# A change to a kernel

A Trainium2 kernel in raw Bass. Each change is traced through the code before it is run; then its result is given, and at the end why.

## The inputs

From the reference program:

~~~python
kernel_name = 'mk_prb_d1_jaxref_r4_f2e13b'
~~~

The reference program's inputs, by name, type and shape:

~~~text
L0_attn_x: float32 [16, 512, 256]
L0_attn_w_qkv: float32 [768, 256]
L0_attn_w_out: float32 [256, 256]
L0_ffn_wqkv: float32 [2, 256, 1536]
L0_ffn_q_scale: float32 [2, 64]
L0_ffn_k_scale: float32 [2, 64]
L0_ffn_wo: float32 [2, 512, 256]
L0_ffn_ln_g: float32 [2, 256]
L0_ffn_ln_b: float32 [2, 256]
L0_ffn_w1: float32 [2, 256, 1364]
L0_ffn_b1: float32 [2, 1364]
L0_ffn_w2: float32 [2, 682, 256]
L0_ffn_b2: float32 [2, 256]
~~~

## The kernel

This version passes the check below. Parts that the changes do not touch are left out, as marked.

~~~python
from contextlib import ExitStack
import numpy as np
import concourse.bass as bass
from concourse import mybir
ALU = mybir.AluOpType
ACT = mybir.ActivationFunctionType
AX = mybir.AxisListType
F32, F16, BF16, I32 = mybir.dt.float32, mybir.dt.float16, mybir.dt.bfloat16, mybir.dt.int32
P = 128
WSCALE = 1024.0
KBOOST = 32.0
EPS = 1e-5
# ... lines 13 to 18 left out
    def up(self, I, n=1):
        self.seen[I.id] = self.seen.get(I.id, 0) + n
        return self.sem, n
    def at(self, I, n):
        return self.sem, I.b * self.per + (n + 1)
    def now(self, I):
        return self.at(I, self.seen[I.id])
    def before(self, I, k):
        return self.sem, (I.b - (k - 1)) * self.per + 1
# ... lines 28 to 30 left out
class Section:
    def __init__(self, name, steps, loop=None):
        self.name, self.steps, self.loop = name, steps, loop
# ... lines 34 to 36 left out
        self.tile, fills, frees = {}, dict.fromkeys(slots, 0), dict.fromkeys(slots, 0)
# ... lines 38 to 42 left out
            last_step = {(step[1].id, key): n for n, step in enumerate(sec.steps["PE"]) for key, _, _ in tiles_of(step)}
# ... lines 44 to 66 left out
def woven(order, **streams):
    found = {}
    for engine in ENGINES:
        found[engine] = []
        for word in (order if isinstance(order, str) else order[engine]).split():
            stream, step = word.split(".")
            kind, *r = step.split(",")
            if stream in streams:
                found[engine].append((kind, streams[stream], *[int(v) for v in r]))
    return found
def joined(*parts):
    return {engine: [step for part in parts for step in part[engine]] for engine in ENGINES}
# ... lines 79 to 112 left out
    def run(self, steps, layer=None):
        for sec in self.ph.sections:
            if sec.loop:
                with self.eng.Fori(sec.loop[0], sec.loop[1]) as i:
                    self.body(sec, steps, i, layer)
            else:
                self.body(sec, steps, None, layer)
    def body(self, sec, steps, i, layer):
        self.sec, self.i, self.layer = sec, i, layer
# ... lines 122 to 138 left out
    def is_full(self, *key):
        s, fills, _, _ = self.ph.plan.tile[(self.sec.name, self.I.id) + key]
        return At((self.ph.full[s], self._count(s, fills, 0) + 2), fills)
    def is_free(self, *key):
        s, _, frees, _ = self.ph.plan.tile[(self.sec.name, self.I.id) + key]
        return At((self.ph.free[s], self._count(s, frees, 1) + 1), frees)
    def is_drained(self, *key):
        s, _, frees, n_free = self.ph.plan.tile[(self.sec.name, self.I.id) + key]
        return At((self.ph.free[s], self._count(s, frees + n_free, 1) + 1), frees + n_free)
    def wait(self, a, b):
        if a[0] is b[0]:
            self.eng.wait_ge(*max(a, b, key=lambda at: at.count))
        else:
            self.eng.wait_ge(*a)
            self.eng.wait_ge(*b)
    def fills(self, *key):
        return self.ph.full[self.slot(*key)], 1
    def frees(self, *key):
        return self.ph.free[self.slot(*key)], 1
    def slot(self, *key):
        return self.ph.plan.tile[(self.sec.name, self.I.id) + key][0]
# ... lines 160 to 167 left out
    half = Dh // 2
# ... lines 169 to 197 left out
def full_attention_phase(nc, counts, x, w_qkv, w_out, out, attn_res):
    B, T, D = x.shape
    NT, NC = T // P, D // P
    H = 16
    DH = D // H
    HG = 4
    NG = H // HG
    VW = P // HG
# ... lines 206 to 209 left out
    S = P // 2
# ... lines 211 to 213 left out
    last = B - 1
    order = {
        "PE": """T.M2,3,0,0 T.M2,3,0,1 T.M2,3,1,0 T.M2,3,1,1 T.MV,3,0,0 T.MV,3,0,1 B.M1,0,0 B.M1,0,1 T.MV,3,1,0 T.MV,3,1,1 T.M2,3,2,0
               B.M1,1,0 T.M2,3,2,1 B.M1,1,1 B.M1,2,0 T.MV,3,2,0 T.MV,3,2,1 T.M2,3,3,0 T.M2,3,3,1 B.M1,2,1 T.MV,3,3,0 B.M1,3,0
               T.MV,3,3,1 B.M1,3,1 B.M1,4,0 B.M1,4,1 T.MO,3 T.MT B.MM,0 B.M1,5,0 B.M1,5,1 T.MP B.M2,0,0,0 B.M1,6,0 B.M2,0,0,1
               B.M1,6,1 B.MV,0,0,0 B.M1,7,0 B.MV,0,0,1 B.M2,0,1,0 B.M1,7,1 B.M2,0,1,1 B.M1,8,0 B.M1,8,1 B.MM,1 B.M2,0,2,0 B.M2,0,2,1
               B.MV,0,1,0 B.MV,0,1,1 B.M2,0,3,0 B.M2,0,3,1 B.MV,0,2,0 B.MV,0,2,1 B.M2,1,0,0 B.M2,1,0,1 B.MV,0,3,0 B.MV,0,3,1
# ... lines 221 to 239 left out
    def a(name, par, add, first=False):
        return Inst(name, par, add, first)
    sections = [
# ... lines 243 to 245 left out
        Section("pairs", joined(woven(order, B=a("B_even", 0, lambda i: i * 2), T=a("T_odd", 1, lambda i: i * 2 - 1),
                                      A=a("A_odd", 1, lambda i: i * 2 + 1)),
                                woven(order, B=a("B_odd", 1, lambda i: i * 2 + 1), T=a("T_even", 0, lambda i: i * 2),
                                      A=a("A_even", 0, lambda i: i * 2 + 2))), loop=(1, B // 2 - 1)),
        Section("end", joined(woven(order, B=a("B_14", 0, lambda i: last - 1), T=a("T_13", 1, lambda i: last - 2),
                                    A=a("A_15", 1, lambda i: last)),
# ... lines 252 to 269 left out
    with ExitStack() as ctx:
        def sb(name, shape, dt):
            return ctx.enter_context(nc.sbuf_tensor("m_" + name, shape, dt))
        ph = Phase(nc, ctx, "m", counts, pools, sections, tiles_of)
        psum = {s: ctx.enter_context(nc.psum_tensor("m_" + s, [P, 1024], F32)) for s in pools["pair"]}
        psum |= {s: ctx.enter_context(nc.psum_tensor("m_" + s, [P, 512], F32)) for s in pools["acc"]}
        wq_h, wq_l = sb("wq_h", [P, NC, 3 * D], F16), sb("wq_l", [P, NC, 3 * D], F16)
# ... lines 277 to 283 left out
        xT_h, xT_l = sb("xT_h", [P, NC, T], F16), sb("xT_l", [P, NC, T], F16)
        rc, rs = [[sb(f"{n}{r}", [P, 2, T], F32) for r in range(2)] for n in ("rc", "rs")]
        hi, lo = [[sb(f"{n}{r}", [P, 2, T], F16) for r in range(2)] for n in ("hi", "lo")]
        QT, KT = [[sb(f"{n}{p}", [P, NP2, T], F16) for p in range(2)] for n in ("QT", "KT")]
        vm = [sb(f"vm{p}", [P, NT, H, VW], F32) for p in range(2)]
        negm, mT = sb("negm", [P, NT, NG, 2, HG // 2], F16), sb("mT", [HG, T], F16)
# ... lines 290 to 292 left out
        oT_h, oT_l = sb("oT_h", [P, NC, T], F16), sb("oT_l", [P, NC, T], F16)
# ... lines 294 to 302 left out
        mrow_done, oT_h_ready = ph.new_signal("mrow_done"), ph.new_signal("oT_h_ready")
# ... lines 304 to 307 left out
        sp_held = ctx.enter_context(nc.semaphore("m_sp_held"))
# ... lines 309 to 315 left out
        def _(pe):
# ... lines 317 to 321 left out
            def xt(I):
# ... lines 323 to 329 left out
            def pq(I, i):
                w.wait(w.is_drained("XT"), w.is_free("PQ", i))
                for half in range(2):
                    n0 = i * D + half * P
# ... lines 334 to 338 left out
            def pv(I):
# ... lines 340 to 355 left out
            def mmax(I, g):
                w.wait(w.is_drained("M1", (g + 1) * HG - 1, NT // 2 - 1), w.is_free("MM", g))
                ps = psum[w.slot("MM", g)][:, :].bitcast(F16)
# ... lines 359 to 403 left out
        def _(act):
# ... lines 405 to 412 left out
            def xt(I):
# ... lines 414 to 416 left out
            def pv(I):
# ... lines 418 to 452 left out
        def _(dve):
# ... lines 454 to 492 left out
            def xt(I):
                dve.wait_ge(*xT_h_ready.at(I, 1))
                dve.tensor_tensor(xT_l[:].rearrange("p c t -> p (c t)"), psum[w.slot("XT")][:, :],
                                  xT_h[:].rearrange("p c t -> p (c t)"), ALU.subtract)\
                    .then_inc(*w.frees("XT"))
            def pq(I, i):
# ... lines 499 to 501 left out
                ps = psum[w.slot("PQ", i)][:, :].rearrange("p (s t) -> p s t", s=2)
# ... lines 503 to 509 left out
            def mo(I, g):
                dve.wait_ge(*w.is_full("MO", g))
                ps = psum[w.slot("MO", g)][:, 0:T].rearrange("p (a v) -> p a v", v=VW)
# ... lines 513 to 546 left out
        def _(sp):
            hold = lambda at: stop(sp, at, sp_held)
# ... lines 549 to 556 left out
            def stack(I, k):
                i, pair = divmod(k, 4)
                dst, order_ = ((QT, (hi, lo, hi)), (KT, (hi, hi, lo)))[i]
                e, half = divmod(pair, 2)
# ... lines 561 to 564 left out
            def lx(I):
# ... lines 566 to 585 left out
def layers_phase(nc, counts, wqkv, q_scale, k_scale, wo, ln_g, ln_b, w1, b1, w2, b2, out, attn_res):
    B, T, D = out.shape
    L = wqkv.shape[0]
    NT, NC = T // P, D // P
    W = P
    INNER = wo.shape[1]
    H = 8
    DH = INNER // H
    NP_ = H // 2
    HID = w2.shape[1]
    NF = -(-HID // P)
    TAIL = HID - (NF - 1) * P
    NK = 2 * (NT - 1) * W + W
    G32 = 32
    HALF = P // 2
    base_cos, base_sin = xpos_tables(T, DH, W, 8.0)
    cos_d = nc.inline_tensor(base_cos, name="xpos_cos").ap()
    sin_d = nc.inline_tensor(base_sin, name="xpos_sin").ap()
    last_only = np.zeros((L, 1), np.float32)
# ... lines 605 to 633 stand in the diff
    def tiles_of(step):
        kind, I, *r = step
# ... lines 636 to 644 stand in the diff
            "RD": lambda: [(("RD", *r), "pair", 1)],
            "RX": lambda: [(("RX", *r), "pair", 1)],
            "WO": lambda: [(("WO",), "pair", 1 if r[0] == 0 else None)],
            "XH": lambda: [(("XH",), "pair", 1)],
            "W1": lambda: [(("W1", *r), "pair", 1)],
            "W2": lambda: [(("W2",), "pair", 1 if r[0] == 0 else None)],
        }.get(kind, lambda: [])()
    with ExitStack() as ctx:
        def sb(name, shape, dt):
            return ctx.enter_context(nc.sbuf_tensor("f_" + name, shape, dt))
        ph = Phase(nc, ctx, "f", counts, pools, sections, tiles_of, outer=L, slow={"QK": 2.5})
        psum = {s: ctx.enter_context(nc.psum_tensor("f_" + s, [P, 1024], F32)) for s in pools["pair"]}
        wq_h, wq_l = sb("wq_h", [P, NC, 3 * INNER], F16), sb("wq_l", [P, NC, 3 * INNER], F16)
# ... lines 658 to 664 left out
        ident, identb, identf = sb("ident", [P, P], F16), sb("identb", [P, P], BF16), sb("identf", [P, P], F32)
        masks, mask0, sel = sb("masks", [P, 2, P], BF16), sb("mask0", [P, 2, P], BF16), sb("sel", [P, H, P], BF16)
        ones = sb("ones", [P, 32], F32)
        zeros = sb("zeros", [P, P], BF16)
        xs = sb("xs", [P, NT, D], F32)
        xT_h, xT_l = sb("xT_h", [P, NC, T + 2], F16), sb("xT_l", [P, NC, T + 2], F16)
# ... lines 671 to 687 stand in the diff
        var, rstd, tmp = sb("var", [P, NT], F32), sb("rstd", [P, NT], F32), sb("tmp", [P, NT], F32)
        xh = sb("xh", [P, NT, D], F32)
# ... lines 690 to 703 stand in the diff
        wq_loaded, w1_loaded, wo_loaded, tables_loaded = S("wq_loaded"), S("w1_loaded"), S("wo_loaded"), S("tables_loaded")
        w_hi, w_lo, w1_scaled, tables_done = S("w_hi"), S("w_lo"), S("w1_scaled"), S("tables_done")
        x_loaded, xT_h_ready, sq_ready, rn_link = S("x_loaded"), S("xT_h_ready"), S("sq_ready"), S("rn_link")
# ... lines 707 to 713 stand in the diff
        q_lo_ready, hs_ready, masked = S("q_lo_ready"), S("hs_ready"), S("masked")
        xT_ready, xhT_ready, xr_loaded = S("xT_ready"), S("xhT_ready"), S("xr_loaded")
        sp_held = ctx.enter_context(nc.semaphore("f_sp_held"))
# ... lines 717 to 721 left out
        def q_hi(r):
            return qst[r][:].rearrange("p h (s d) -> p (h s) d", s=2).rearrange("p (c x) d -> p c x d", x=4)[:, :, 0::3, :]
        def q_lo(r):
            return qst[r][:].rearrange("p h (s d) -> p (h s) d", s=2).rearrange("p (c x) d -> p c x d", x=4)[:, :, 1:3, :]
# ... lines 726 to 734 left out
        def _(pe):
# ... lines 736 to 738 left out
            def weight_bias(I):
# ... lines 740 to 747 left out
                mm.then_inc(*w.fills("WB"))
                pe.wait_ge(*w_lo.at(K, 4))
                pe.wait_ge(*tables_done.at(K, 4))
            def to_columns(key, src, ready):
                pe.wait_ge(*ready)
                pe.wait_ge(*w.is_free(key))
                for c in range(NC):
                    for t in range(NT):
                        mm = pe.transpose(psum[w.slot(key)][:, c * T + t * P:c * T + (t + 1) * P],
                                          src[:, t, c * P:(c + 1) * P], identf[:])
                mm.then_inc(*w.fills(key))
            def xt(I):
# ... lines 760 to 795 stand in the diff
                ps = psum[w.slot("LM")][:, :].bitcast(BF16)
                for t in range(NT):
                    mm = pe.transpose(ps[:, t * P:(t + 1) * P], negm4[:, t].rearrange("p g h -> p (g h)"), identb[:])
                mm.then_inc(*w.fills("LM"))
            def l2(I, hp):
                w.wait(w.is_drained("LM"), w.is_free("L2", 2 * hp))
                pe.wait_ge(*w.is_free("L2", 2 * hp + 1))
# ... lines 803 to 815 left out
                for j in range(NT):
                    for e in range(2):
                        half = slice(e * HALF, (e + 1) * HALF)
                        mm = pe.matmul(dst(e, j), KL[half, hp, j * W:(j + 1) * W], QT[half, 2 * hp + e, q(j)], start=False, stop=True,
                                       skip_group_check=True)
                        if j == NT - 1:
                            mm.then_inc(*w.fills("L2", 2 * hp + e))
            def pv(I, hp):
                pe.wait_ge(*masked.at(I, 2 * (2 * hp + 2)))
                pe.wait_ge(*w.is_free("PV", hp))
                ps = psum[w.slot("PV", hp)]
# ... lines 827 to 832 left out
                for i in range(2):
                    pe.matmul(ps[i * DH + 32:i * DH + 64, T:T + W], zeros[:, 0:32], zeros[:, :], start=True, stop=False,
                              skip_group_check=True)
                for j0 in range(0, NT, 2):
                    for i in range(2):
                        for j in (j0, j0 + 1):
                            n = min(2 * W, T - j * W)
                            r0 = i * DH + 32 * (j % 2)
                            mm = pe.matmul(ps[r0:r0 + 32, T + j * W:T + j * W + n], ones[:],
                                           Pl[(2 * hp + i) % 4][:, 2 * j * W:2 * j * W + n], start=(j == 0), stop=(j >= NT - 2),
                                           skip_group_check=True)
                mm.then_inc(*w.fills("PV", hp))
            def rd(I, hp):
# ... lines 846 to 849 left out
            def rx(I, hp):
# ... lines 851 to 856 left out
            def to_rows(key, tiles, cs, n_k, parts, w_h, w_l):
                for t in tiles:
                    for c in cs:
                        for k, (a_, b_) in enumerate(((parts[0], w_h), (parts[0], w_l), (parts[1], w_h))):
                            mm = pe.matmul(psum[w.slot(key)][:, t * D:(t + 1) * D], a_[:, c, t * P:(t + 1) * P], b_[:, c, :],
                                           start=(c == 0 and k == 0 and t % 2 == 0), stop=(c == n_k - 1 and k == 2),
                                           skip_group_check=True)
                return mm
            def wo_(I, c):
# ... lines 866 to 871 left out
            def xh_(I):
                to_columns("XH", xh, xh_ready.at(I, 1))
            def w1_(I, f):
                pe.wait_ge(*xhT_ready.at(I, 1))
                pe.wait_ge(*w.is_free("W1", f))
                for g in range(2):
                    for c in range(NC):
                        for k, (a_, b_) in enumerate(((w1_h, xhT_h), (w1_l, xhT_h), (w1_h, xhT_l))):
                            mm = pe.matmul(psum[w.slot("W1", f)][0:rows(f), g * T:(g + 1) * T], a_[:, c, hidden(g, f)], b_[:, c, :],
                                           start=(c == 0 and k == 0), stop=(c == NC - 1 and k == 2))
                mm.then_inc(*w.fills("W1", f))
            def w2_(I, part):
                if part == 0:
                    pe.wait_ge(*w.is_free("W2"))
                pe.wait_ge(*hl_ready.at(I, NF * (part + 1) // 3))
                mm = to_rows("W2", range(NT), range(NF * part // 3, NF * (part + 1) // 3), NF, (hT_h, hT_l), w2_h, w2_l)
# ... lines 888 to 895 stand in the diff
            act.wait_ge(const_done, N_CONST)
            def weight_hi(I):
                K = layer_inst(w.layer)
                act.wait_ge(*wq_loaded.at(K, wq_loaded.per))
                act.activation(wq_h[:], st_q, ACT.Copy, scale=WSCALE).then_inc(*w_hi.up(K))
                act.wait_ge(*wo_loaded.at(K, wo_loaded.per))
                act.activation(wo_h[:], st_o, ACT.Copy, scale=WSCALE).then_inc(*w_hi.up(K))
                act.activation(w2_h[:, 0:NF - 1, :], st_2[:, 0:NF - 1, :], ACT.Copy, scale=WSCALE)
                act.activation(w2_h[0:TAIL, NF - 1, :], st_2[0:TAIL, NF - 1, :], ACT.Copy, scale=WSCALE).then_inc(*w_hi.up(K))
                act.wait_ge(*w1_scaled.at(K, NC))
                act.activation(w1_h[:], st_1, ACT.Copy).then_inc(*w_hi.up(K))
# ... lines 907 to 912 stand in the diff
            def qk(I, t):
                act.wait_ge(*w.is_full("QK", t))
# ... lines 915 to 933 stand in the diff
                               psum[w.slot("STb", t)][:, :].bitcast(F16)[:, 0:NP_ * P].rearrange("p (h t) -> p h t", h=NP_),
                               ACT.Copy).then_inc(*w.frees("STb", t))
            def lm(I):
                act.wait_ge(*w.is_full("LM"))
                act.activation(mT[:], psum[w.slot("LM")][:, :].bitcast(BF16)[:, 0:T], ACT.Copy).then_inc(*w.frees("LM"))
            def l2(I, hp):
                if hp >= 2:
                    act.wait_ge(*w.is_full("PV", hp - 2))
                for h in (2 * hp, 2 * hp + 1):
                    act.wait_ge(*w.is_full("L2", h))
# ... lines 944 to 949 stand in the diff
            def rd(I, hp):
                act.wait_ge(*rden_ready.at(I, hp + 1))
# ... lines 952 to 958 stand in the diff
            def w1_(I, f):
                n = rows(f)
                act.wait_ge(*w.is_full("W1", f))
                act.activation(G[f % 2][0:n, :], psum[w.slot("W1", f)][0:n, T:2 * T], ACT.Gelu, bias=bias[0:n, 1, f:f + 1],
                               scale=1 / WSCALE).then_inc(*g_ready.up(I))
            def h1(I, f):
                n = rows(f)
                act.wait_ge(*w.is_drained("W1", f))
                act.activation(hT_h[0:n, f, :], hp_[f % 2][0:n, :], ACT.Copy, scale=1 / WSCALE).then_inc(*hh_ready.up(I))
# ... lines 968 to 974 stand in the diff
            w = Walk(ph, dve, "DVE", B)
            dve.memset(mT[:], 0.0).then_inc(const_done, 1)
            dve.memset(negm4[:].rearrange("p t g h -> p (t g h)"), 0.0).then_inc(const_done, 1)
            dve.memset(ones[:], 1.0).then_inc(const_done, 1)
            dve.memset(zeros[:], 0.0).then_inc(const_done, 1)
            dve.memset(x1s[:].rearrange("p t d -> p (t d)"), 0.0).then_inc(const_done, 1)
            for m in (xT_h, xT_l):
# ... lines 982 to 987 stand in the diff
            def weights(I):
                K = layer_inst(w.layer)
                dve.wait_ge(*w_hi.at(K, 1))
                dve.scalar_tensor_tensor(wq_l[:], st_q, WSCALE, wq_h[:], ALU.mult, ALU.subtract).then_inc(*w_lo.up(K))
                dve.wait_ge(*w_hi.at(K, 2))
                dve.scalar_tensor_tensor(wo_l[:], st_o, WSCALE, wo_h[:], ALU.mult, ALU.subtract).then_inc(*w_lo.up(K))
# ... lines 994 to 996 left out
                dve.scalar_tensor_tensor(w2_l[0:TAIL, NF - 1, :], st_2[0:TAIL, NF - 1, :], WSCALE, w2_h[0:TAIL, NF - 1, :],
                                         ALU.mult, ALU.subtract).then_inc(*w_lo.up(K))
                dve.wait_ge(*tables_loaded.at(K, tables_loaded.per))
                for i in range(2):
                    dve.tensor_tensor(cos_t[:, :, i, :], cos_t[:, :, i, :],
                                      qk_scale[:, i:i + 1, :].to_broadcast([P, NT, DH]), ALU.mult).then_inc(*tables_done.up(K))
# ... lines 1003 to 1021 left out
            def xt(I):
                dve.wait_ge(*xT_h_ready.at(I, 1))
                dve.tensor_tensor(xT_l[:, :, 1:T + 1], psum[w.slot("XT")][:, :].rearrange("p (c t) -> p c t", c=NC),
                                  xT_h[:, :, 1:T + 1], ALU.subtract).then_inc(*w.frees("XT"))
                dve.memset(mark_x[:], 0.0).then_inc(*xT_ready.up(I))
            def qk(I, t):
                ps = psum[w.slot("QK", t)]
# ... lines 1029 to 1043 left out
                ins.then_inc(*w.frees("QK", t))
            def rn_(I):
# ... lines 1046 to 1048 left out
                def flat(m):
                    return m[:].rearrange("p t h -> p (t h)")
                dve.wait_ge(*ss_ready.at(I, NT))
                dve.wait_ge(*u_ready.before(I, 1))
                link(dve.tensor_scalar(flat(ss), flat(ss), (NORM_MIN * WSCALE) ** 2, None, ALU.max))
# ... lines 1054 to 1067 stand in the diff
            def rd(I, hp):
                dve.wait_ge(*w.is_full("RD", hp))
                dve.tensor_reduce(den[:], psum[w.slot("RD", hp)][:, 0:T].rearrange("p (t i e r) -> p t i e r", t=NT, i=2, e=2)[:, :, :, :, 0],
                                  AX.X, ALU.add).then_inc(*w.frees("RD", hp))
                dve.wait_ge(*w.is_drained("RD", hp))
# ... lines 1073 to 1083 stand in the diff
                dve.wait_ge(*w.is_full("WO"))
                dve.wait_ge(*xr_loaded.at(I, 16))
                dve.wait_ge(*shifted.before(I, 1))
                dve.wait_ge(*xb_ready.before(I, 1))
                dve.scalar_tensor_tensor(x1[:].rearrange("p t d -> p (t d)"), psum[w.slot("WO")][:, :], 1 / WSCALE,
                                         xr[:].rearrange("p t d -> p (t d)"), ALU.mult, ALU.add).then_inc(*w.frees("WO"))
                dve.memset(mark_v[:], 0.0).then_inc(*x1_ready.up(I))
            def zb(I):
                dve.wait_ge(*xb_ready.at(I, 1))
                dve.wait_ge(*ar_loaded.at(I, 16))
                dve.scalar_tensor_tensor(xb[:].rearrange("p t d -> p (t d)"), ar[:].rearrange("p t d -> p (t d)"), is_last[:, 0:1],
                                         xb[:].rearrange("p t d -> p (t d)"), ALU.mult, ALU.add).then_inc(*z_ready.up(I))
            def ln(I):
# ... lines 1097 to 1102 stand in the diff
                    ins = dve.bn_stats(stats[:, t, 1, :], x1s[:, t, :])
                link(ins)
                dve.memset(mark_v[:], 0.0)
                for t in range(NT):
# ... lines 1107 to 1115 left out
            def xh_(I):
                dve.wait_ge(*xhT_h_ready.at(I, 1))
                dve.tensor_tensor(xhT_l[:].rearrange("p c t -> p (c t)"), psum[w.slot("XH")][:, :],
                                  xhT_h[:].rearrange("p c t -> p (c t)"), ALU.subtract).then_inc(*w.frees("XH"))
                dve.memset(mark_h[:], 0.0).then_inc(*xhT_ready.up(I))
            def w1_(I, f):
# ... lines 1122 to 1125 left out
                dve.scalar_tensor_tensor(hp_[f % 2][0:n, :], psum[w.slot("W1", f)][0:n, 0:T], bias[0:n, 0, f:f + 1],
                                         G[f % 2][0:n, :], ALU.add, ALU.mult).then_inc(*w.frees("W1", f))
            def w2_(I, part):
# ... lines 1129 to 1132 left out
                dve.scalar_tensor_tensor(xb[:].rearrange("p t d -> p (t d)"), psum[w.slot("W2")][:, :], 1 / WSCALE,
                                         xb[:].rearrange("p t d -> p (t d)"), ALU.mult, ALU.add).then_inc(*w.frees("W2"))
# ... lines 1135 to 1138 left out
        def _(pool):
# ... lines 1140 to 1147 left out
            for n, g in enumerate(range(0, P, G32)):
                pool.wait_ge(mask_done, 3 + n)
                pool.affine_select(out=sel[:], in_=sel[:], compare_op=ALU.not_equal, fill=1.0, base=-g,
                                   pattern=[[-1, H], [0, P]], channel_multiplier=1).then_inc(mask_done, 1)
            pool.affine_select(out=masks[:, 0, :], in_=masks[:, 0, :], compare_op=ALU.is_ge, fill=MASKED, base=0,
                               pattern=[[1, P]], channel_multiplier=-1).then_inc(mask_done, 1)
            pool.memset(mask0[:, 0, :], MASKED).then_inc(mask_done, 1)
# ... lines 1155 to 1158 left out
            def qk(I, t):
                pool.wait_ge(*w.is_drained("QK", t))
                pool.tensor_tensor(u[t][:], u[t][:], bt[:], ALU.add).then_inc(*bt_used.up(I))
            def nm(I, t):
                pool.wait_ge(*bt_used.at(I, t + 1))
                pool.wait_ge(*rn_ready.at(I, 1))
# ... lines 1165 to 1174 stand in the diff
                pool.tensor_tensor(hT_l[0:n, f, :], hp_[f % 2][0:n, :], hT_h[0:n, f, :], ALU.subtract).then_inc(*hl_ready.up(I))
            def l2(I, hp):
                for h in (2 * hp, 2 * hp + 1):
                    pool.wait_ge(*w.is_drained("L2", h))
                    pool.tensor_tensor(mark_l[:, h:h + 1], mark_p[:], mark_p[:], ALU.add)
                    own = Pl[h % 4][:].rearrange("p (j k) -> p j k", k=W)[:, 0:2 * NT - 1:2, :]
                    nxt = Pl[h % 4][:].rearrange("p (j k) -> p j k", k=W)[:, 1:2 * NT - 1:2, :]
                    pool.affine_select(out=own, in_=own, compare_op=ALU.is_ge, fill=0.0, base=0,
                                       pattern=[[0, NT], [1, W]], channel_multiplier=-1).then_inc(*masked.up(I))
                    pool.affine_select(out=nxt, in_=nxt, compare_op=ALU.is_ge, fill=0.0, base=0,
                                       pattern=[[0, NT - 1], [-1, W]], channel_multiplier=1).then_inc(*masked.up(I))
# ... lines 1186 to 1192 left out
        def _(sp):
            hold = lambda at: stop(sp, at, sp_held)
            w = Walk(ph, sp, "SP", B)
            ph.start_credits(sp)
            def weights(I):
# ... lines 1198 to 1223 left out
            def xt(I):
                hold(xT_ready.before(I, 1))
                sp.dma_start(xs[:], out_v[I.local]).then_inc(*x_loaded.up(I, 16))
            def xr_(I):
                hold(x1_ready.before(I, 1))
                sp.dma_start(xr[:], out_v[I.local]).then_inc(*xr_loaded.up(I, 16))
            def lx(I):
                hold(x1_ready.at(I, 1))
# ... lines 1232 to 1238 stand in the diff
                    return
# ... lines 1240 to 1246 stand in the diff
    return ph.measured()
def program(nc, counts, x, w_qkv, w_out, wqkv, q_scale, k_scale, wo, ln_g, ln_b, w1, b1, w2, b2, out):
    attn_res = nc.dram_tensor("attn_res", x.shape, F32, kind="Internal").ap()
# ... lines 1250 to 1255 left out
    at = np.arange(n).reshape(3, -1)
# ... lines 1257 to 1273 left out
~~~

## The check

Each version is built for the chip and then run in the instruction-level simulator with its race detector on. The run must end, and the outputs must be finite and agree with the reference within bounds. A version can fail by a data race, a semaphore race, a deadlock, NaN or inf, wrong values, a read of memory that it has not written, or a refusal by the build. The simulator fills memory that was never written with NaN and refuses most reads of bytes that still belong to an earlier tile.

## Change 1, to the kernel above

~~~diff
--- before.py
+++ after.py
@@ -604,30 +604,24 @@
     last_only = np.zeros((L, 1), np.float32)
     last_only[L - 1] = 1.0
     last_only_d = nc.inline_tensor(last_only, name="last_only").ap()
-    order = {
-        "PE": """A.XT F.W1,0 A.QK,0 A.QK,1 A.QK,2 A.QK,3 F.W1,1 F.W1,2 F.W1,3 A.ST,0 F.W1,4 F.W1,5 A.ST,1 A.ST,2 F.W2,0 A.ST,3 F.W2,1
-               A.L1,0 A.L1,1 A.L1,2 A.L1,3 A.L1,4 A.L1,5 A.L1,6 A.L1,7 F.W2,2 A.LM A.L2,0 A.L2,1 A.L2,2 A.PV,0 A.RD,0 A.PV,1 A.RX,0
-               A.L2,3 A.RD,1 A.PV,2 A.RX,1 N.XH A.RD,2 A.PV,3 A.RX,2 A.WO,0 A.RD,3 A.WO,1 A.RX,3 A.WO,2 A.WO,3""",
-        "ACT": """A.XT F.W1,0 A.QK,0 A.QK,1 A.QK,2 A.QK,3 F.W1,1 F.H1,0 F.W1,2 F.H1,1 A.HI,0 F.W1,3 F.H1,2 A.HI,1 A.ST,0 F.H1,3 A.HI,2
-               F.W1,4 F.W1,5 A.ST,1 A.HI,3 A.ST,2 A.ST,3 F.H1,4 F.H1,5 A.LM A.L2,0 A.L2,1 A.PV,0 A.L2,2 A.RD,0 A.PV,1 A.L2,3 A.RD,1
-               A.OL,0 A.PV,2 A.OL,1 N.XH A.RD,2 A.PV,3 A.RD,3 A.OL,2 A.OL,3""",
-        "DVE": """A.XT F.W1,0 A.QK,0 A.QK,1 A.QK,2 A.QK,3 A.RN F.W1,1 F.W1,2 F.W1,3 A.SH,0 A.SH,1 A.SH,2 F.W1,4 F.W1,5 F.W2,0 F.W2,1
-               A.SH,3 A.L1,0 A.L1,1 A.L1,2 A.L1,3 A.L1,4 A.L1,5 A.L1,6 A.L1,7 A.LM F.W2,2 N.LN A.RD,0 A.RX,0 A.RD,1 A.OL,0 A.RX,1
-               A.OL,1 A.RD,2 N.XH N.ZB A.RX,2 A.WO,0 A.RD,3 A.OL,2 A.WO,1 A.RX,3 A.OL,3 A.WO,2 A.WO,3""",
-        "POOL": """A.QK,0 A.QK,1 A.QK,2 F.H1,0 A.QK,3 A.NM,0 F.H1,1 A.SQ,0 A.NM,1 F.H1,2 A.SQ,1 A.NM,2 F.H1,3 A.SQ,2 A.NM,3 A.SQ,3 F.H1,4
-               F.H1,5 A.L2,0 A.L2,1 A.L2,2 N.LS A.L2,3""",
-        "SP": """A.XT A.XR F.W2,0 N.LX F.W2,1 F.W2,2""",
-    }
-    last_order = """F.W1,0 N.LX F.W1,1 F.H1,0 N.LN F.W1,2 F.H1,1 F.W1,3 F.H1,2 F.W1,4 F.H1,3 F.W1,5 F.H1,4 F.W2,0 N.XH F.H1,5
-                    F.W2,1 F.W2,2 N.LS N.ZB"""
+    order = """C.V,0 A.XT C.V,1 C.ST,0 C.V,2 C.ST,1 C.V,3 C.ST,2 C.XR C.ST,3 A.QK,0 C.L1,0 C.L1,1 C.L1,2 C.L1,3 A.QK,1 F.W1,0 C.LM A.QK,2
+               F.W1,1 F.H1,0 A.QK,3 C.L2,0 C.L2,1 F.W1,2 C.PV,0 A.RN F.H1,1 C.RD,0 C.PV,1 C.RX,0 C.OL,0 C.L2,2 F.W1,3 C.RD,1 F.H1,2 A.NM,0 A.HI,0 A.SQ,0
+               A.SH,0 C.RX,1 C.OL,1 C.L2,3 A.NM,1 A.HI,1 A.SQ,1 A.SH,1 F.W1,4 F.H1,3 C.PV,2 C.RD,2 F.W1,5 F.H1,4 C.PV,3 C.RX,2 C.OL,2 A.NM,2 A.HI,2
+               A.SQ,2 A.SH,2 C.RD,3 F.H1,5 C.WO,0 A.NM,3 A.HI,3 A.SQ,3 A.SH,3 C.WO,1 C.RX,3 C.OL,3 F.W2,0 C.WO,2 F.W2,1 C.WO,3 F.W2,2
+               N.LX N.LN N.LS N.XH N.ZB"""
+    last_order = """C.V,0 C.V,1 C.ST,0 C.V,2 C.ST,1 C.V,3 C.ST,2 C.XR C.ST,3 C.L1,0 C.L1,1 C.L1,2 C.L1,3 F.W1,0 C.LM F.W1,1 F.H1,0 C.L2,0
+               C.L2,1 F.W1,2 C.PV,0 F.H1,1 C.RD,0 C.PV,1 C.RX,0 C.OL,0 C.L2,2 F.W1,3 C.RD,1 F.H1,2 C.RX,1 C.OL,1 C.L2,3 F.W1,4 F.H1,3
+               C.PV,2 C.RD,2 F.W1,5 F.H1,4 C.PV,3 C.RX,2 C.OL,2 C.RD,3 F.H1,5 C.WO,0 C.WO,1 C.RX,3 C.OL,3 F.W2,0 C.WO,2 F.W2,1 C.WO,3
+               F.W2,2 N.LX N.LN N.LS N.XH N.ZB"""
     a = lambda n, add: Inst(n, 0, add)
     prep = a("prep", lambda i: 0)
     sections = [
         Section("weights", {engine: [("WB", prep)] for engine in ENGINES}),
         Section("first", woven(order, A=a("A_first", lambda i: 0))),
-        Section("second", woven(order, A=a("A_second", lambda i: 1), N=a("N_second", lambda i: 0))),
-        Section("rounds", woven(order, A=a("A", lambda i: i), N=a("N", lambda i: i - 1), F=a("F", lambda i: i - 2)), loop=(2, B)),
-        Section("last", joined(woven(last_order, N=a("N_last", lambda i: B - 1), F=a("F_late", lambda i: B - 2)),
+        Section("second", woven(order, A=a("A_second", lambda i: 1), C=a("C_second", lambda i: 0), N=a("N_second", lambda i: 0))),
+        Section("rounds", woven(order, A=a("A", lambda i: i), C=a("C", lambda i: i - 1), N=a("N", lambda i: i - 1),
+                                F=a("F", lambda i: i - 2)), loop=(2, B)),
+        Section("last", joined(woven(last_order, C=a("C_last", lambda i: B - 1), N=a("N_last", lambda i: B - 1), F=a("F_late", lambda i: B - 2)),
                                woven(order, F=a("F_last", lambda i: B - 1)))),
     ]
     pools = {"pair": ["p0", "p1", "p2", "p3"]}
@@ -636,9 +630,10 @@
         return {
             "WB": lambda: [(("WB",), "pair", 1)],
             "XT": lambda: [(("XT",), "pair", 1)],
-            "QK": lambda: [(("QK", *r), "pair", 1), (("V", *r), "pair", 1)],
+            "QK": lambda: [(("QK", *r), "pair", 1)],
+            "V": lambda: [(("V", *r), "pair", 1)],
             "ST": lambda: [(("STa", *r), "pair", 1), (("STb", *r), "pair", 1)],
-            "L1": lambda: [(("L1", *r), "pair", 1)],
+            "L1": lambda: [(("L1", 2 * r[0] + e), "pair", 1) for e in range(2)],
             "LM": lambda: [(("LM",), "pair", 1)],
             "L2": lambda: [(("L2", 2 * r[0] + e), "pair", 1) for e in range(2)],
             "PV": lambda: [(("PV", *r), "pair", 1)],
@@ -671,17 +666,17 @@
         u = [sb(f"u{t}", [P, 2 * INNER], F32) for t in range(NT)]
         bt, sq = sb("bt", [P, 2 * INNER], F32), sb("sq", [P, 2 * INNER], F32)
         ss, rn, rt = [sb(n, [P, NT, 2 * H], F32) for n in ("ss", "rn", "rt")]
-        qst, khh = [[sb(f"{n}{r}", [P, H, 2 * DH], F16) for r in range(2)] for n in ("qst", "khh")]
-        klt = [sb(f"klt{r}", [P, INNER], F16) for r in range(2)]
-        qkt = sb("qkt", [P, 3, H, T], F16)
-        QT, KH, KL = qkt[:, 0], qkt[:, 1], qkt[:, 2, 0:NP_]
+        qst, khh = [[sb(f"{n}{t}", [P, H, 2 * DH], F16) for t in range(NT)] for n in ("qst", "khh")]
+        klt = [sb(f"klt{t}", [P, INNER], F16) for t in range(NT)]
+        qkt = sb("qkt", [P, 2 * H + NP_, T], F16)
+        QT, KH, KL = qkt[:, 0:H], qkt[:, H:2 * H], qkt[:, 2 * H:]
         vl = sb("vl", [P, NT, INNER], F32)
         negm, negm4, mT = sb("negm", [P, NT, H], BF16), sb("negm4", [P, NT, P // G32, G32], BF16), sb("mT", [P, T], BF16)
-        Pl = [sb(f"Pl{r}", [P, NK], F32) for r in range(4)]
+        Pall = sb("Pl", [P, 4, NK], F32)
+        Pl = [Pall[:, r, :] for r in range(4)]
         od = [sb(f"od{r}", [P, 2, T], F32) for r in range(2)]
         den, rden = sb("den", [P, NT, 2], F32), [sb(f"rden{r}", [P, NT, 2], F32) for r in range(2)]
         X = [sb(f"X{r}", [P, NT, 2, DH], F32) for r in range(2)]
-        o = [sb(f"o{r}", [P, T], F32) for r in range(2)]
         oT_h, oT_l = sb("oT_h", [P, NP_, T], F16), sb("oT_l", [P, NP_, T], F16)
         x1, x1s, xb = sb("x1", [P, NT, D], F32), sb("x1s", [P, NT, D // 2], F32), sb("xb", [P, NT, D], F32)
         stats, mv = sb("stats", [P, NT, 2, 6], F32), sb("mv", [P, NT, 2], F32)
@@ -690,14 +685,12 @@
         xhT_h, xhT_l = sb("xhT_h", [P, NC, T], F16), sb("xhT_l", [P, NC, T], F16)
         G, hp_ = [[sb(f"{n}{r}", [P, T], F32) for r in range(2)] for n in ("G", "hp")]
         hT_h, hT_l = sb("hT_h", [P, NF, T], F16), sb("hT_l", [P, NF, T], F16)
-        ar, xr = sb("ar", [P, NT, D], F32), sb("xr", [P, NT, D], F32)
+        ar, xr = xh, sb("xr", [P, NT, D], F32)
         mark_v, mark_p = sb("mark_v", [1, 1], F32), sb("mark_p", [1, 1], F32)
-        mark_l = sb("mark_l", [1, H], F32)
+        mark_l, mark_a = sb("mark_l", [1, H], F32), sb("mark_a", [1, 1], F32)
         mark_x, mark_h = sb("mark_x", [1, 1], F32), sb("mark_h", [1, 1], F32)
-        flat = qkt[:].rearrange("p a h t -> p (a h t)").bitcast(F32)
-        n_q = NC * 3 * INNER
-        st_q = flat[:, 0:n_q].rearrange("p (c n) -> p c n", c=NC)
-        st_1 = flat[:, n_q:n_q + NC * 2 * HID].rearrange("p (c n) -> p c n", c=NC)
+        st_q = qkt[:].rearrange("p h t -> p (h t)").bitcast(F32)[:, 0:NC * 3 * INNER].rearrange("p (c n) -> p c n", c=NC)
+        st_1 = Pall[:].rearrange("p r k -> p (r k)")[:, 0:NC * 2 * HID].rearrange("p (c n) -> p c n", c=NC)
         st_2 = hT_h[:].rearrange("p f t -> p (f t)").bitcast(F32).rearrange("p (f n) -> p f n", f=NF)
         st_o = u[0][:].rearrange("p (f n) -> p f n", f=NP_)
         S = ph.new_signal
@@ -707,7 +700,7 @@
         bt_used, u_ready, hi_ready, ss_ready, stack_ready = S("bt_used"), S("u_ready"), S("hi_ready"), S("ss_ready"), S("stack_ready")
         rden_ready, x_ready, oT_h_ready, oT_l_ready = S("rden_ready"), S("x_ready"), S("oT_h_ready"), S("oT_l_ready")
         negm_ready = S("negm_ready")
-        rn_ready = S("rn_ready")
+        rn_ready, vl_ready = S("rn_ready"), S("vl_ready")
         x1_ready, shifted, ar_loaded, xb_ready, z_ready = S("x1_ready"), S("shifted"), S("ar_loaded"), S("xb_ready"), S("z_ready")
         ln_link, xh_ready, xhT_h_ready = S("ln_link"), S("xh_ready"), S("xhT_h_ready")
         g_ready, hh_ready, hl_ready, y_stored = S("g_ready"), S("hh_ready"), S("hl_ready"), S("y_stored")
@@ -760,36 +753,47 @@
                 to_columns("XT", xs, x_loaded.at(I, 16))
             def qk(I, t):
                 pe.wait_ge(*xT_ready.at(I, 1))
-                for key, cols in (("QK", (0, INNER)), ("V", (2 * INNER,))):
-                    pe.wait_ge(*w.is_free(key, t))
-                    for i, n0 in enumerate(cols):
-                        for c in range(NC):
-                            at = slice(t * P + 1 - c, (t + 1) * P + 1 - c)
-                            for k, (a_, b_) in enumerate(((xT_h, wq_h), (xT_h, wq_l), (xT_l, wq_h))):
-                                mm = pe.matmul(psum[w.slot(key, t)][:, i * INNER:(i + 1) * INNER], a_[:, c, at],
-                                               b_[:, c, n0:n0 + INNER], start=(c == 0 and k == 0), stop=(c == NC - 1 and k == 2))
-                    mm.then_inc(*w.fills(key, t))
+                pe.wait_ge(*w.is_free("QK", t))
+                project("QK", t, (0, INNER))
+            def project(key, t, cols):
+                for i, n0 in enumerate(cols):
+                    for c in range(NC):
+                        at = slice(t * P + 1 - c, (t + 1) * P + 1 - c)
+                        for k, (a_, b_) in enumerate(((xT_h, wq_h), (xT_h, wq_l), (xT_l, wq_h))):
+                            mm = pe.matmul(psum[w.slot(key, t)][:, i * INNER:(i + 1) * INNER], a_[:, c, at],
+                                           b_[:, c, n0:n0 + INNER], start=(c == 0 and k == 0), stop=(c == NC - 1 and k == 2))
+                mm.then_inc(*w.fills(key, t))
+            def v_(I, t):
+                pe.wait_ge(*xT_ready.at(I, 1))
+                pe.wait_ge(*w.is_free("V", t))
+                project("V", t, (2 * INNER,))
             def st(I, t):
-                r = t % 2
                 for key, ready, parts in (("STa", q_lo_ready, (qst, khh)), ("STb", stack_ready, (klt,))):
                     pe.wait_ge(*ready.at(I, t + 1))
                     pe.wait_ge(*w.is_free(key, t))
                     ps = psum[w.slot(key, t)][:, :].bitcast(F16)
                     for i, m in enumerate(parts):
                         for h in range(H if key == "STa" else NP_):
-                            src = m[r][:, h, :] if key == "STa" else m[r][:, h * P:(h + 1) * P]
+                            src = m[t][:, h, :] if key == "STa" else m[t][:, h * P:(h + 1) * P]
                             mm = pe.transpose(ps[:, (i * H + h) * P:(i * H + h + 1) * P], src, ident[:])
                     mm.then_inc(*w.fills(key, t))
-            def l1(I, h):
-                w.wait(w.is_drained("STa", NT - 1), w.is_free("L1", h))
-                ps = psum[w.slot("L1", h)]
+            def l1(I, hp):
+                w.wait(w.is_drained("STa", NT - 1), w.is_free("L1", 2 * hp))
+                pe.wait_ge(*w.is_free("L1", 2 * hp + 1))
+                tiles = [psum[w.slot("L1", 2 * hp + e)] for e in range(2)]
+                for n in range(NT):
+                    for ps in tiles:
+                        pe.matmul(ps[:, 2 * n * W:2 * (n + 1) * W], identb[:],
+                                  (mask0 if n == 0 else masks)[:].rearrange("p a k -> p (a k)"),
+                                  start=True, stop=False, skip_group_check=True)
                 for n in range(NT):
                     lo = 1 if n == 0 else 0
-                    pe.matmul(ps[:, 2 * n * W:2 * (n + 1) * W], identb[:], (mask0 if n == 0 else masks)[:].rearrange("p a k -> p (a k)"),
-                              start=True, stop=False, skip_group_check=True)
-                    mm = pe.matmul(ps[:, (2 * n + lo) * W:2 * (n + 1) * W], QT[:, h, n * W:(n + 1) * W],
-                                   KH[:, h, (n - 1 + lo) * W:(n + 1) * W], start=False, stop=True, skip_group_check=True)
-                mm.then_inc(*w.fills("L1", h))
+                    for e, ps in enumerate(tiles):
+                        half = slice(e * HALF, (e + 1) * HALF)
+                        mm = pe.matmul(ps[:, (2 * n + lo) * W:2 * (n + 1) * W], QT[half, 2 * hp + e, n * W:(n + 1) * W],
+                                       KH[half, 2 * hp + e, (n - 1 + lo) * W:(n + 1) * W], start=False, stop=True, skip_group_check=True)
+                        if n == NT - 1:
+                            mm.then_inc(*w.fills("L1", 2 * hp + e))
             def lm(I):
                 pe.wait_ge(*negm_ready.at(I, 1))
                 pe.wait_ge(*w.is_free("LM"))
@@ -888,8 +892,8 @@
                 if part == 2:
                     mm.then_inc(*w.fills("W2"))
             with pe.Fori(0, L) as layer:
-                w.run({"WB": weight_bias, "XT": xt, "QK": qk, "ST": st, "L1": l1, "LM": lm, "L2": l2, "PV": pv, "RD": rd,
-                       "RX": rx, "WO": wo_, "XH": xh_, "W1": w1_, "W2": w2_}, layer)
+                w.run({"WB": weight_bias, "XT": xt, "QK": qk, "V": v_, "ST": st, "L1": l1, "LM": lm, "L2": l2, "PV": pv,
+                       "RD": rd, "RX": rx, "WO": wo_, "XH": xh_, "W1": w1_, "W2": w2_}, layer)
         @block.scalar
         def _(act):
             w = Walk(ph, act, "ACT", B)
@@ -907,6 +911,7 @@
                 act.wait_ge(*w_lo.at(K, 4))
                 act.wait_ge(*tables_done.at(K, 4))
             def xt(I):
+                act.wait_ge(*vl_ready.before(I, 1))
                 act.wait_ge(*w.is_full("XT"))
                 act.activation(xT_h[:, :, 1:T + 1], psum[w.slot("XT")][:, :].rearrange("p (c t) -> p c t", c=NC), ACT.Copy)\
                     .then_inc(*xT_h_ready.up(I))
@@ -915,19 +920,22 @@
                 if t > 0:
                     act.wait_ge(*ss_ready.at(I, t))
                 act.activation(sq[:], psum[w.slot("QK", t)][:, :], ACT.Square).then_inc(*sq_ready.up(I))
+            def v_(I, t):
                 act.wait_ge(*w.is_full("V", t))
                 act.activation(vl[:, t, :], psum[w.slot("V", t)][:, 0:INNER], ACT.Copy, scale=1 / WSCALE).then_inc(*w.frees("V", t))
+                if t == NT - 1:
+                    act.wait_ge(*w.is_drained("V", t))
+                    act.activation(mark_a[:], mark_a[:], ACT.Copy).then_inc(*vl_ready.up(I))
             def hi(I, t):
-                r = t % 2
                 act.wait_ge(*u_ready.at(I, t + 1))
                 src = u[t][:].rearrange("p (i h d) -> p i h d", i=2, h=H)
-                act.activation(q_hi(r), src[:, 0].rearrange("p (c e) d -> p c e d", e=2), ACT.Copy)
-                act.activation(khh[r][:, :, :].rearrange("p h (s d) -> p h s d", s=2),
+                act.activation(q_hi(t), src[:, 0].rearrange("p (c e) d -> p c e d", e=2), ACT.Copy)
+                act.activation(khh[t][:, :, :].rearrange("p h (s d) -> p h s d", s=2),
                                src[:, 1].unsqueeze(2).to_broadcast([P, H, 2, DH]), ACT.Copy).then_inc(*hi_ready.up(I))
             def st(I, t):
                 act.wait_ge(*w.is_full("STa", t))
-                act.activation(qkt[:, 0:2, :, t * P:(t + 1) * P],
-                               psum[w.slot("STa", t)][:, :].bitcast(F16).rearrange("p (a h t) -> p a h t", a=2, h=H),
+                act.activation(qkt[:, 0:2 * H, t * P:(t + 1) * P],
+                               psum[w.slot("STa", t)][:, :].bitcast(F16).rearrange("p (h t) -> p h t", h=2 * H),
                                ACT.Copy).then_inc(*w.frees("STa", t))
                 act.wait_ge(*w.is_full("STb", t))
                 act.activation(KL[:, :, t * P:(t + 1) * P],
@@ -944,6 +952,10 @@
                     act.activation(Pl[h % 4][:], psum[w.slot("L2", h)][:, 0:NK], ACT.Exp, scale=1 / KBOOST)\
                         .then_inc(*w.frees("L2", h))
             def pv(I, hp):
+                if hp >= 2:
+                    act.wait_ge(*oT_l_ready.at(I, hp - 1))
+                else:
+                    act.wait_ge(*oT_l_ready.before(I, 1))
                 act.wait_ge(*w.is_full("PV", hp))
                 act.activation(od[hp % 2][:].rearrange("p a t -> p (a t)"), psum[w.slot("PV", hp)][:, :], ACT.Copy)\
                     .then_inc(*w.frees("PV", hp))
@@ -952,7 +964,7 @@
                 act.activation(X[hp % 2][:], rden[hp % 2][:].unsqueeze(3).to_broadcast([P, NT, 2, DH]), ACT.Copy).then_inc(*x_ready.up(I))
             def ol(I, hp):
                 act.wait_ge(*w.is_drained("RX", hp))
-                act.activation(oT_h[:, hp, :], o[hp % 2][:], ACT.Copy).then_inc(*oT_h_ready.up(I))
+                act.activation(oT_h[:, hp, :], od[hp % 2][:, 0, :], ACT.Copy).then_inc(*oT_h_ready.up(I))
             def xh_(I):
                 act.wait_ge(*w.is_full("XH"))
                 act.activation(xhT_h[:].rearrange("p c t -> p (c t)"), psum[w.slot("XH")][:, :], ACT.Copy).then_inc(*xhT_h_ready.up(I))
@@ -968,7 +980,7 @@
                 act.wait_ge(*hh_ready.now(I))
                 act.activation(hp_[f % 2][0:n, :], hp_[f % 2][0:n, :], ACT.Copy, scale=1 / WSCALE).then_inc(*hs_ready.up(I))
             with act.Fori(0, L) as layer:
-                w.run({"WB": weight_hi, "XT": xt, "QK": qk, "HI": hi, "ST": st, "LM": lm, "L2": l2, "PV": pv, "RD": rd, "OL": ol,
+                w.run({"WB": weight_hi, "XT": xt, "QK": qk, "V": v_, "HI": hi, "ST": st, "LM": lm, "L2": l2, "PV": pv, "RD": rd, "OL": ol,
                        "XH": xh_, "W1": w1_, "H1": h1}, layer)
         @block.vector
         def _(dve):
@@ -982,6 +994,7 @@
                 dve.memset(m[:, :, 0:2], 0.0)
             for m in (hT_h, hT_l, w2_h, w2_l):
                 dve.memset(m[:, NF - 1, :], 0.0)
+            dve.memset(mark_a[:], 0.0)
             dve.memset(mark_v[:], 0.0).then_inc(const_done, 1)
             dve.wait_ge(const_done, N_CONST - 2)
             dve.memset(mark_v[:], 0.0).then_inc(const_done, 2)
@@ -1054,14 +1067,14 @@
                 rsqrt(dve, link, flat(ss), flat(rn), flat(rt))
                 dve.memset(mark_v[:], 0.0).then_inc(*rn_ready.up(I))
             def sh(I, t):
-                r = t % 2
                 dve.wait_ge(*hi_ready.at(I, t + 1))
-                dve.tensor_tensor(klt[r][:].rearrange("p (h d) -> p h d", h=H), u[t][:, INNER:].rearrange("p (h d) -> p h d", h=H),
-                                  khh[r][:, :, 0:DH], ALU.subtract).then_inc(*stack_ready.up(I))
-            def l1(I, h):
-                dve.wait_ge(*w.is_full("L1", h))
-                dve.tensor_reduce(negm[:, :, h], psum[w.slot("L1", h)][:, :].rearrange("p (n k) -> p n k", n=NT),
-                                  AX.X, ALU.max, negate=True).then_inc(*w.frees("L1", h))
+                dve.tensor_tensor(klt[t][:].rearrange("p (h d) -> p h d", h=H), u[t][:, INNER:].rearrange("p (h d) -> p h d", h=H),
+                                  khh[t][:, :, 0:DH], ALU.subtract).then_inc(*stack_ready.up(I))
+            def l1(I, hp):
+                for h in (2 * hp, 2 * hp + 1):
+                    dve.wait_ge(*w.is_full("L1", h))
+                    dve.tensor_reduce(negm[:, :, h], psum[w.slot("L1", h)][:, :].rearrange("p (n k) -> p n k", n=NT),
+                                      AX.X, ALU.max, negate=True).then_inc(*w.frees("L1", h))
             def lm(I):
                 dve.wait_ge(*w.is_drained("L1", H - 1))
                 dve.tensor_copy(negm4[:, :, :, 0:H], negm[:].unsqueeze(2).to_broadcast([P, NT, P // G32, H])).then_inc(*negm_ready.up(I))
@@ -1073,11 +1086,11 @@
                 dve.reciprocal(rden[hp % 2][:], den[:]).then_inc(*rden_ready.up(I))
             def rx(I, hp):
                 dve.wait_ge(*w.is_full("RX", hp))
-                dve.tensor_tensor(o[hp % 2][:], psum[w.slot("RX", hp)][:, 0:T], od[hp % 2][:, 0, :], ALU.mult)\
+                dve.tensor_tensor(od[hp % 2][:, 0, :], psum[w.slot("RX", hp)][:, 0:T], od[hp % 2][:, 0, :], ALU.mult)\
                     .then_inc(*w.frees("RX", hp))
             def ol(I, hp):
                 dve.wait_ge(*oT_h_ready.at(I, hp + 1))
-                dve.tensor_tensor(oT_l[:, hp, :], o[hp % 2][:], oT_h[:, hp, :], ALU.subtract).then_inc(*oT_l_ready.up(I))
+                dve.tensor_tensor(oT_l[:, hp, :], od[hp % 2][:, 0, :], oT_h[:, hp, :], ALU.subtract).then_inc(*oT_l_ready.up(I))
             def wo_(I, c):
                 if c < NP_ - 1:
                     return
@@ -1097,6 +1110,7 @@
                 def link(ins):
                     ins.then_inc(*ln_link.up(I))
                     dve.wait_ge(*ln_link.now(I))
+                dve.wait_ge(*z_ready.before(I, 1))
                 dve.wait_ge(*shifted.at(I, 32))
                 for t in range(NT):
                     dve.bn_stats(stats[:, t, 0, :], x1[:, t, 0:D // 2])
@@ -1165,10 +1179,9 @@
                 pool.tensor_tensor(u[t][:].rearrange("p (h d) -> p h d", d=DH), u[t][:].rearrange("p (h d) -> p h d", d=DH),
                                    rn[:, t, :].unsqueeze(2).to_broadcast([P, 2 * H, DH]), ALU.mult).then_inc(*u_ready.up(I))
             def sq_(I, t):
-                r = t % 2
                 pool.wait_ge(*hi_ready.at(I, t + 1))
-                pool.tensor_tensor(q_lo(r), u[t][:, 0:INNER].rearrange("p (c e d) -> p c e d", c=NP_, e=2),
-                                   q_hi(r), ALU.subtract).then_inc(*q_lo_ready.up(I))
+                pool.tensor_tensor(q_lo(t), u[t][:, 0:INNER].rearrange("p (c e d) -> p c e d", c=NP_, e=2),
+                                   q_hi(t), ALU.subtract).then_inc(*q_lo_ready.up(I))
             def h1(I, f):
                 n = rows(f)
                 pool.wait_ge(*hs_ready.at(I, f + 1))
@@ -1232,7 +1245,8 @@
                 hold(xh_ready.before(I, 1))
                 sp.dma_start(x1s[1:P, :, :], x1[0:P - 1, :, D // 2:D]).then_inc(*shifted.up(I, 16))
                 sp.dma_start(x1s[0:1, 1:NT, :], x1[P - 1:P, 0:NT - 1, D // 2:D]).then_inc(*shifted.up(I, 16))
-                hold(z_ready.before(I, 1))
+            def xh_(I):
+                hold(xhT_ready.at(I, 1))
                 sp.dma_start(ar[:], res_v[I.local]).then_inc(*ar_loaded.up(I, 16))
             def w2_(I, part):
                 if part < 2:
@@ -1240,7 +1254,7 @@
                 hold(w.is_drained("W2"))
                 sp.dma_start(out_v[I.local], xb[:]).then_inc(*y_stored.up(I, 16))
             with sp.Fori(0, L) as layer:
-                w.run({"WB": weights, "XT": xt, "XR": xr_, "LX": lx, "W2": w2_}, layer)
+                w.run({"WB": weights, "XT": xt, "XR": xr_, "LX": lx, "XH": xh_, "W2": w2_}, layer)
             end = Inst("after", 0, None)
             end.b = L * B
             hold(y_stored.at(end, 0))
~~~

### Trace

1. The diff, in order.
   - `order` changes from a per-engine dict to one string for all engines. A stream `C` is added (V, ST, L1, LM, L2, PV, RD, RX, OL, WO, XR), one instance behind `A` (XT, QK, RN, NM, HI, SQ, SH). `last_order` and the sections change to match.
   - `tiles_of`: `QK` loses its V tile, `V` is its own step, and `L1` takes two tiles per step.
   - Buffers: `qst`, `khh` and `klt` get one buffer per t. `qkt` becomes `[P, 2*H+NP_, T]`. `Pl` becomes slices of `Pall`, `o` is removed, `ar` becomes `xh`, and `st_1` moves into `Pall`. `mark_a` and `vl_ready` are added.
   - PE: `project` and `v_` are added, and `l1` handles a head pair with all the mask matmuls first.
   - ACT: `xt` gains a wait on `vl_ready`, `v_` is added, `hi` and `st` are re-indexed, `pv` gains `oT_l_ready` waits, and `ol` reads `od`.
   - DVE: `mark_a` memset, `sh`, `l1`, `rx` and `ol` changed, and `ln` gains a wait on `z_ready.before`.
   - POOL: `sq_` is re-indexed. SP: the load of `ar` moves to `xh_`.

2. The common order. `woven` does `order if isinstance(order, str) else order[engine]`, so a string gives every engine the same sequence, filtered by stream name. In "first", only A words remain. In "second" the words start `C.V,0 A.XT C.V,1 C.ST,0 C.V,2 C.ST,1 C.V,3 C.ST,2`, with A as instance 1 and C as instance 0. In "rounds" the start is the same, with A = i and C = i-1. ACT's table now holds `"XT"`, `"V"` and `"ST"`, so ACT issues V,0 then XT then V,1 and so on.

3. Sizes. From the XT view, NC*T = 1024. With W1 using `g * T:(g + 1) * T` in a 1024-column tile and L1 using four spans of 2*128, T = 512, NT = 4 and NC = 2. Then D = 256, INNER = 512 and H = 8. `qst` and `khh` each grow by 4096 bytes and `klt` by 2048. `qkt` falls from 24576 to 20480 bytes, `o` gives back 4096 and `ar` 4096. The net is a fall of about 2048 bytes. `st_q` needs 3072 floats of the 5120 that `qkt` holds. `st_1` needs at most 4*768 = 3072 of the 4*896 = 3584 in `Pall`. Nothing overflows.

4. Reuse of `qst[t]`, `khh[t]` and `klt[t]`. Can A.HI,t of instance i overwrite what PE's C.ST,t of i-1 still reads? ACT's `st` waits for `is_full("STa", t)` and `is_full("STb", t)`, and every C.ST precedes every A.HI in the string. SH and SQ wait for `hi_ready.at(I, t + 1)`, which ACT raises afterwards. The reads are done, and this closes.

5. Reuse of `xT_h`. PE's C.V,1 to C.V,3 read instance i-1's columns, while ACT's A.XT writes instance i's. What keeps them apart is `act.wait_ge(*vl_ready.before(I, 1))`, the first line of ACT's `xt`. Which count does it demand? `before(I, k)` gives `(I.b - (k - 1)) * self.per + 1`, hence `I.b * per + 1` for k = 1. `at(I, n)` gives `I.b * per + n + 1`, so the idle value is 1 and instance b ends at (b+1)*per+1. The only increment in the printed code is in `v_`, under `if t == NT - 1:`, so per = 1.

6. Running it for layer 0.
   - "first": A is instance 0, so ACT waits for 0*1+1 = 1, the starting credit, which `sp_done`-style credits supply through `ph.start_credits(sp)`; it passes. (The name is only `start_credits`; its body is left out.) No V step runs in this section.
   - "second": ACT runs `v_(C, 0)` with t = 0, which drains tile V,0 and does not touch `vl_ready`. ACT then runs `xt(A)` with I.b = 1 and waits for `vl_ready >= 2`. The value is 1. The raise to 2 stands in `v_(C, 3)`, which ACT reaches only after XT, V,1, ST,0, V,2 and ST,1.

7. Could another engine raise it, or could ACT run ahead? `vl_ready.up(I)` stands once, on an ACT activation. The Trainium skill, on PSUM and the engine queues, states that ScalarE's queue is strict FIFO, so the later activation cannot pass the blocked one. Could `before` mean an older instance? SP's `hold(xT_ready.before(I, 1))` before reloading `xs` needs the immediately preceding instance, the same reading. With per = 1 the demand is exactly instance 0's V, whose last part lies behind the wait. No printed line sorts the steps; the bodies of `Phase` and `Walk.body` are left out, and nothing printed shows a reordering.

8. The other engines at that point. PE can fill V,1 and more until slots run short, but it cannot drain them: V's `frees` is ACT's. DVE's `xt` waits for `xT_h_ready.at(I, 1)`, raised by the blocked ACT step. PE's A.QK waits for `xT_ready`, behind DVE. The whole chain hangs on ACT waiting for itself. In "rounds" each trip has the same shape, but it is not reached.

9. L1's bits. Tiles n = 0 and n = 1 are 256 fp32 columns each in one 2 KiB bank. All masks now go first with `start=True`, so the mask of n = 1 clears the bits of n = 0. The Trainium skill's PSUM page says that the next matmul without `first_mm` then overwrites. The logits of n = 0 and n = 2 lose their masks where they are written, and `negm` becomes a maximum over a superset. Since `l2` masks P after the exponent, this shifts mainly the stabiliser and may stay within bounds. It comes after step 6's point in any case.

10. Remaining places. `rx` writes `od` in place; ACT's next `pv` on that buffer waits for `oT_l_ready.at(I, hp - 1)`, raised by DVE's `ol` after its read, and `hp < 2` waits for the previous instance. `ol` on ACT waits for `is_drained("RX", hp)`. `mark_a` is set by a memset before the last `const_done` increments. `ar` over `xh`: the load holds for `xhT_ready.at(I, 1)`, after PE has transposed `xh`, and `ln` waits for `z_ready.before(I, 1)`, so the next `xh` write follows the last `ar` read. These close.

11. Weighing. Step 9 is a possible value fault, reached later. Step 6 is certain on every schedule of the printed sequence: in "second", ACT waits for an increment that stands further down its own in-order queue. The forecast is a deadlock.

Verdict before the run: it deadlocks (chance of passing: 5 in 100).

### Result

The version deadlocked.

~~~text
DeadlockException: Deadlock detected!
simulate(): machine quiescent with 20 timeline(s) still parked — deadlock:
  Core 0: ACT waits for an instruction of its own.
  The program has branches, so an instruction said to be still to come may never run.
  Core 0: ACT is stuck at I-8882 (RegisterAlu, just before kernel.py:916): f_vl_ready (Sem165) is
~~~

## Trying a fix

Steps 6 and 7 found this: `f_vl_ready` at kernel.py:916 is `vl_ready.before(I, 1)` in ACT's `xt`; its raise stands in ACT's later `C.V,3`. The message's values are cut off. `A.XT` must follow `C.V,3`, keeping the guard. Step 9's cleared L1 mask bits are mended too.

~~~diff
--- before.py
+++ after.py
@@ -605,5 +605,5 @@
     last_only[L - 1] = 1.0
     last_only_d = nc.inline_tensor(last_only, name="last_only").ap()
-    order = """C.V,0 A.XT C.V,1 C.ST,0 C.V,2 C.ST,1 C.V,3 C.ST,2 C.XR C.ST,3 A.QK,0 C.L1,0 C.L1,1 C.L1,2 C.L1,3 A.QK,1 F.W1,0 C.LM A.QK,2
+    order = """C.V,0 C.V,1 C.ST,0 C.V,2 C.ST,1 C.V,3 A.XT C.ST,2 C.XR C.ST,3 A.QK,0 C.L1,0 C.L1,1 C.L1,2 C.L1,3 A.QK,1 F.W1,0 C.LM A.QK,2
                F.W1,1 F.H1,0 A.QK,3 C.L2,0 C.L2,1 F.W1,2 C.PV,0 A.RN F.H1,1 C.RD,0 C.PV,1 C.RX,0 C.OL,0 C.L2,2 F.W1,3 C.RD,1 F.H1,2 A.NM,0 A.HI,0 A.SQ,0
                A.SH,0 C.RX,1 C.OL,1 C.L2,3 A.NM,1 A.HI,1 A.SQ,1 A.SH,1 F.W1,4 F.H1,3 C.PV,2 C.RD,2 F.W1,5 F.H1,4 C.PV,3 C.RX,2 C.OL,2 A.NM,2 A.HI,2
@@ -786,5 +786,5 @@
                         pe.matmul(ps[:, 2 * n * W:2 * (n + 1) * W], identb[:],
                                   (mask0 if n == 0 else masks)[:].rearrange("p a k -> p (a k)"),
-                                  start=True, stop=False, skip_group_check=True)
+                                  start=(n % 2 == 0), stop=False, skip_group_check=True)
                 for n in range(NT):
                     lo = 1 if n == 0 else 0
~~~

ACT now raises `vl_ready` in `C.V,3` before `A.XT` waits for it, while the wait still keeps `xT_h` from being overwritten early. Each L1 bank is cleared once, by the mask of even n; the odd mask overwrites on clear bits, and both logits then add. The new order shifts the slot plan, whose code is left out, and a race in the two-stage pipeline may have been hidden. Printed dependencies otherwise run forwards, so passing is more likely. Chance of passing: 69 in 100.

The patched version passed the check.

The pass confirms that moving `A.XT` behind `C.V,3` removes the deadlock; the patched version was not run on a chip. The fault is cured, with the `vl_ready` wait kept. Because the string is shared, PE's `A.XT` moves too, which gives up its place among the V steps. It is not proven that the check needed the `start=(n % 2 == 0)` hunk.

## Why change 1 failed

The deciding rule comes from the code and the message: a wait must not stand ahead, on one in-order queue, of an increment that its count needs. The passing kernel above had no such signal, because V was projected inside `A.QK`, before PE's next `A.XT`, and ACT's `xt` waited for that transpose.

A chip would hang too: the Trainium skill's PSUM page calls ScalarE's queue strict FIFO. Not run there.

The trace in hindsight. Step 6 decided it, on the counts that step 5 derives. Three of the steps that the forecast rests on touch left-out lines: step 5 takes `per` from the printed increments, since the code that sets it is left out, step 6 takes the starting credit from `start_credits`, whose body is not printed, and step 7 assumes that no left-out code sorts the steps; the message that ACT waits for an instruction of its own bears out the assumption of step 7. Step 9's lost masks at n = 0 and n = 2 are mended in the patched version. The failing version deadlocked and the patched version carries both hunks, so neither of the two shows what they would have done to the outputs.

To carry over. When a pipelined kernel delays part of an instance and adds a buffer-reuse wait, find the step and the instance whose raise the wait counts, and check that neither that raise nor anything it needs stands behind the wait. If the raise is on the waiting engine, it must come earlier in that engine's own order. Start with the first section where both instances run.
